# Per-group score run-ahead in the layer 1 attention loop of a two-layer Bass kernel

A Trainium2 kernel in raw Bass, reviewed for correctness before it was run.

## The reference

~~~python
import numpy as np
import jax
import jax.numpy as jnp
def _softmax(x, axis=-1):
    return jax.nn.softmax(x, axis=axis)
def _gelu(x):
    return jax.nn.gelu(x, approximate=True)
def _silu(x):
    return jax.nn.silu(x)
def _sigmoid(x):
    return jax.nn.sigmoid(x)
def _layernorm(x, axis=-1, eps=1e-05):
    m = jnp.mean(x, axis=axis, keepdims=True)
    v = jnp.var(x, axis=axis, keepdims=True)
    return (x - m) / jnp.sqrt(v + eps)
def _scatter_add(tgt, idx, src, axis=0):
    return tgt.at[idx].add(src)
def _segment_sum(src, seg, n):
    return jax.ops.segment_sum(src, seg, n)
kernel_name = 'mk_recurrent_d2_jaxref_r8_0a98ec'
def setup_inputs(seed: int=0):
    np.random.seed(seed)
    _w = jnp.asarray
    def _L0_attn_setup():
        import jax, jax.numpy as jnp
        import numpy as np
        DIM = 256
        N_HEAD = 16
        N_KV_HEAD = 4
        DQK = 128
        DV = DIM // N_HEAD
        N_REP = N_HEAD // N_KV_HEAD
        WIN = 64
        FRONT = 32
        SEQ = 512
        THETA = 10000.0
        def rope_cos_sin(seq_len, dim, theta=THETA):
            inv_freq = 1.0 / theta ** (np.arange(0, dim, 2)[:dim // 2].astype(np.float32) / dim)
            t = np.arange(seq_len, dtype=np.float32)
            ang = np.outer(t, inv_freq)
            return (jnp.asarray(np.cos(ang)), jnp.asarray(np.sin(ang)))
        def apply_rope(x, cos, sin):
            xr = x[..., 0::2]
            xi = x[..., 1::2]
            c = cos[None, :, None, :]
            s = sin[None, :, None, :]
            out_r = xr * c - xi * s
            out_i = xr * s + xi * c
            return jnp.stack([out_r, out_i], axis=-1).reshape(x.shape)
        def build_mask(seq_len, window, front):
            i = jnp.arange(seq_len)[:, None]
            j = jnp.arange(seq_len)[None, :]
            band = (j <= i) & (j > i - window)
            front_ok = (j < front) & (j <= i - window)
            allowed = band | front_ok
            return jnp.where(allowed, 0.0, -jnp.inf).astype(jnp.float32)
        key = jax.random.key(seed)
        ks = jax.random.split(key, 5)
        B = 1
        scale_in = 1.0 / np.sqrt(DIM)
        x = jax.random.normal(ks[0], (B, SEQ, DIM), dtype=jnp.float32)
        wq = jax.random.normal(ks[1], (DIM, N_HEAD * DQK), dtype=jnp.float32) * scale_in
        wk = jax.random.normal(ks[2], (DIM, N_KV_HEAD * DQK), dtype=jnp.float32) * scale_in
        wv = jax.random.normal(ks[3], (DIM, N_KV_HEAD * DV), dtype=jnp.float32) * scale_in
        wo = jax.random.normal(ks[4], (N_HEAD * DV, DIM), dtype=jnp.float32) * scale_in
        return {'x': x, 'wq': wq, 'wk': wk, 'wv': wv, 'wo': wo}
    _L0_attn_in = _L0_attn_setup()
    def _L0_ffn_setup():
        import jax, jax.numpy as jnp
        import numpy as np
        GROUP_SIZE = 64
        def ternary_quant(w_fp32, g=GROUP_SIZE):
            w = w_fp32.astype(jnp.bfloat16)
            w_g = w.reshape(-1, g)
            scale = jnp.clip(jnp.mean(jnp.abs(w_g), axis=-1, keepdims=True), 1e-08, None)
            q = jnp.clip(jnp.round(w_g / scale), -1, 1)
            w_hat = (q * scale).reshape(w.shape)
            return w + jax.lax.stop_gradient(w_hat - w)
        def rms_norm(x):
            eps = jnp.finfo(x.dtype).eps.astype(jnp.float32)
            xf = x.astype(jnp.float32)
            inv = jax.lax.rsqrt(jnp.mean(xf * xf, axis=-1, keepdims=True) + eps)
            return (xf * inv).astype(x.dtype)
        key = jax.random.key(seed)
        k1, k2, k3 = jax.random.split(key, 3)
        B, S, D = (2, 256, 256)
        H = 4 * D
        x = jax.random.normal(k1, (B, S, D), dtype=jnp.float32).astype(jnp.bfloat16)
        w_gate_up = jax.random.normal(k2, (2 * H, D), dtype=jnp.float32) * 0.02
        w_proj = jax.random.normal(k3, (D, H), dtype=jnp.float32) * 0.02
        return {'x': x, 'w_gate_up': w_gate_up, 'w_proj': w_proj}
    _L0_ffn_in = _L0_ffn_setup()
    def _L1_attn_setup():
        import jax, jax.numpy as jnp
        import numpy as np
        HIDDEN = 256
        HEADS = 16
        HEAD_DIM = HIDDEN // HEADS
        B, S = (2, 256)
        key = jax.random.key(seed)
        ks = jax.random.split(key, 9)
        scale = 1.0 / np.sqrt(HIDDEN)
        inp = {'X': jax.random.normal(ks[0], (B, S, HIDDEN), dtype=jnp.float32), 'Wq': jax.random.normal(ks[1], (HIDDEN, HIDDEN), dtype=jnp.float32) * scale, 'bq': jax.random.normal(ks[2], (HIDDEN,), dtype=jnp.float32) * 0.01, 'Wk': jax.random.normal(ks[3], (HIDDEN, HIDDEN), dtype=jnp.float32) * scale, 'bk': jax.random.normal(ks[4], (HIDDEN,), dtype=jnp.float32) * 0.01, 'Wv': jax.random.normal(ks[5], (HIDDEN, HIDDEN), dtype=jnp.float32) * scale, 'bv': jax.random.normal(ks[6], (HIDDEN,), dtype=jnp.float32) * 0.01, 'Wo': jax.random.normal(ks[7], (HIDDEN, HIDDEN), dtype=jnp.float32) * scale, 'bo': jax.random.normal(ks[8], (HIDDEN,), dtype=jnp.float32) * 0.01}
        return inp
    _L1_attn_in = _L1_attn_setup()
    def _L1_ffn_setup():
        import jax, jax.numpy as jnp
        import numpy as np
        key = jax.random.key(seed)
        k1, k2, k3, k4, k5 = jax.random.split(key, 5)
        B, L, H, N = (2, 256, 256, 1024)
        x = jax.random.normal(k1, (B, L, H), dtype=jnp.float32)
        W0 = jax.random.normal(k2, (N, H), dtype=jnp.float32) * (1.0 / np.sqrt(H))
        bias0 = jax.random.normal(k3, (N,), dtype=jnp.float32) * 0.02
        W1 = jax.random.normal(k4, (H, N), dtype=jnp.float32) * (1.0 / np.sqrt(N))
        bias1 = jax.random.normal(k5, (H,), dtype=jnp.float32) * 0.02
        return {'x': x, 'W0': W0, 'bias0': bias0, 'W1': W1, 'bias1': bias1}
    _L1_ffn_in = _L1_ffn_setup()
    _d = {'L0_attn_x': _L0_attn_in['x'], 'L0_attn_wq': _L0_attn_in['wq'], 'L0_attn_wk': _L0_attn_in['wk'], 'L0_attn_wv': _L0_attn_in['wv'], 'L0_attn_wo': _L0_attn_in['wo'], 'L0_ffn_w_gate_up': _L0_ffn_in['w_gate_up'], 'L0_ffn_w_proj': _L0_ffn_in['w_proj'], 'L1_attn_Wq': _L1_attn_in['Wq'], 'L1_attn_bq': _L1_attn_in['bq'], 'L1_attn_Wk': _L1_attn_in['Wk'], 'L1_attn_bk': _L1_attn_in['bk'], 'L1_attn_Wv': _L1_attn_in['Wv'], 'L1_attn_bv': _L1_attn_in['bv'], 'L1_attn_Wo': _L1_attn_in['Wo'], 'L1_attn_bo': _L1_attn_in['bo'], 'L1_ffn_W0': _L1_ffn_in['W0'], 'L1_ffn_bias0': _L1_ffn_in['bias0'], 'L1_ffn_W1': _L1_ffn_in['W1'], 'L1_ffn_bias1': _L1_ffn_in['bias1']}
    _x0 = _d['L0_attn_x']
    _d['L0_attn_x'] = jax.random.normal(jax.random.fold_in(jax.random.key(seed), 1), (4, 512, 256), dtype=_x0.dtype)
    del _x0
    return _d
def reference(L0_attn_x, L0_attn_wq, L0_attn_wk, L0_attn_wv, L0_attn_wo, L0_ffn_w_gate_up, L0_ffn_w_proj, L1_attn_Wq, L1_attn_bq, L1_attn_Wk, L1_attn_bk, L1_attn_Wv, L1_attn_bv, L1_attn_Wo, L1_attn_bo, L1_ffn_W0, L1_ffn_bias0, L1_ffn_W1, L1_ffn_bias1):
    def _L0_attn_ref(x, wq, wk, wv, wo):
        import jax, jax.numpy as jnp
        import numpy as np
        DIM = 256
        N_HEAD = 16
        N_KV_HEAD = 4
        DQK = 128
        DV = DIM // N_HEAD
        N_REP = N_HEAD // N_KV_HEAD
        WIN = 64
        FRONT = 32
        SEQ = 512
        THETA = 10000.0
        def rope_cos_sin(seq_len, dim, theta=THETA):
            inv_freq = 1.0 / theta ** (np.arange(0, dim, 2)[:dim // 2].astype(np.float32) / dim)
            t = np.arange(seq_len, dtype=np.float32)
            ang = np.outer(t, inv_freq)
            return (jnp.asarray(np.cos(ang)), jnp.asarray(np.sin(ang)))
        def apply_rope(x, cos, sin):
            xr = x[..., 0::2]
            xi = x[..., 1::2]
            c = cos[None, :, None, :]
            s = sin[None, :, None, :]
            out_r = xr * c - xi * s
            out_i = xr * s + xi * c
            return jnp.stack([out_r, out_i], axis=-1).reshape(x.shape)
        def build_mask(seq_len, window, front):
            i = jnp.arange(seq_len)[:, None]
            j = jnp.arange(seq_len)[None, :]
            band = (j <= i) & (j > i - window)
            front_ok = (j < front) & (j <= i - window)
            allowed = band | front_ok
            return jnp.where(allowed, 0.0, -jnp.inf).astype(jnp.float32)
        B, S, _ = x.shape
        q = (x @ wq).reshape(B, S, N_HEAD, DQK)
        k = (x @ wk).reshape(B, S, N_KV_HEAD, DQK)
        v = (x @ wv).reshape(B, S, N_KV_HEAD, DV)
        cos, sin = rope_cos_sin(S, DQK)
        q = apply_rope(q, cos, sin)
        k = apply_rope(k, cos, sin)
        q = q.transpose(0, 2, 1, 3)
        k = k.transpose(0, 2, 1, 3)
        v = v.transpose(0, 2, 1, 3)
        k = jnp.repeat(k, N_REP, axis=1)
        v = jnp.repeat(v, N_REP, axis=1)
        mask = build_mask(S, WIN, FRONT)
        scores = jnp.einsum('bhqd,bhkd->bhqk', q, k) / np.sqrt(DQK).astype(np.float32)
        scores = scores + mask[None, None, :, :]
        attn = jax.nn.softmax(scores, axis=-1)
        out = jnp.einsum('bhqk,bhkd->bhqd', attn, v)
        out = out.transpose(0, 2, 1, 3).reshape(B, S, N_HEAD * DV)
        return out @ wo
    def _L0_ffn_ref(x, w_gate_up, w_proj):
        import jax, jax.numpy as jnp
        import numpy as np
        GROUP_SIZE = 64
        def ternary_quant(w_fp32, g=GROUP_SIZE):
            w = w_fp32.astype(jnp.bfloat16)
            w_g = w.reshape(-1, g)
            scale = jnp.clip(jnp.mean(jnp.abs(w_g), axis=-1, keepdims=True), 1e-08, None)
            q = jnp.clip(jnp.round(w_g / scale), -1, 1)
            w_hat = (q * scale).reshape(w.shape)
            return w + jax.lax.stop_gradient(w_hat - w)
        def rms_norm(x):
            eps = jnp.finfo(x.dtype).eps.astype(jnp.float32)
            xf = x.astype(jnp.float32)
            inv = jax.lax.rsqrt(jnp.mean(xf * xf, axis=-1, keepdims=True) + eps)
            return (xf * inv).astype(x.dtype)
        wq_gu = ternary_quant(w_gate_up)
        gu = jnp.einsum('bsd,hd->bsh', x, wq_gu)
        gate, up = jnp.split(gu, 2, axis=-1)
        h = jax.nn.silu(gate) * up
        hn = rms_norm(h)
        wq_p = ternary_quant(w_proj)
        return jnp.einsum('bsh,dh->bsd', hn, wq_p)
    def _L1_attn_ref(X, Wq, bq, Wk, bk, Wv, bv, Wo, bo):
        import jax, jax.numpy as jnp
        import numpy as np
        HIDDEN = 256
        HEADS = 16
        HEAD_DIM = HIDDEN // HEADS
        B, S = (2, 256)
        b, s, _ = X.shape
        Q = X @ Wq + bq
        K = X @ Wk + bk
        V = X @ Wv + bv
        q = Q.reshape(b, s, HEADS, HEAD_DIM).transpose(0, 2, 1, 3)
        k = K.reshape(b, s, HEADS, HEAD_DIM).transpose(0, 2, 1, 3)
        v = V.reshape(b, s, HEADS, HEAD_DIM).transpose(0, 2, 1, 3)
        scores = jnp.einsum('bhqd,bhkd->bhqk', q, k) / np.sqrt(HEAD_DIM)
        attn = jax.nn.softmax(scores, axis=-1)
        out = jnp.einsum('bhqk,bhkd->bhqd', attn, v)
        out = out.transpose(0, 3, 2, 1).reshape(b, s, HEADS * HEAD_DIM)
        return out @ Wo + bo
    def _L1_ffn_ref(x, W0, bias0, W1, bias1):
        import jax, jax.numpy as jnp
        import numpy as np
        B, L, H = x.shape
        X = x.reshape(-1, H).astype(jnp.float16)
        D = jnp.dot(X.astype(jnp.float32), W0.T) + bias0
        D = jax.nn.gelu(D, approximate=False).astype(jnp.float16)
        E = jnp.dot(D.astype(jnp.float32), W1.T) + bias1
        return E.astype(jnp.float16).reshape(B, L, H)
    x = L0_attn_x
    xn = _layernorm(x, axis=-1)
    s = _L0_attn_ref(xn, L0_attn_wq, L0_attn_wk, L0_attn_wv, L0_attn_wo)
    g = _silu(_L0_ffn_ref(xn, L0_ffn_w_gate_up, L0_ffn_w_proj))
    x = x + s * g
    xn = _layernorm(x, axis=-1)
    s = _L1_attn_ref(xn, L1_attn_Wq, L1_attn_bq, L1_attn_Wk, L1_attn_bk, L1_attn_Wv, L1_attn_bv, L1_attn_Wo, L1_attn_bo)
    g = _silu(_L1_ffn_ref(xn, L1_ffn_W0, L1_ffn_bias0, L1_ffn_W1, L1_ffn_bias1))
    x = x + s * g
    return x
_drawn_inputs = setup_inputs
def setup_inputs(seed=0):
    import zlib
    import numpy as np
    out = dict(_drawn_inputs(seed))
    spreads = {}
    factors = {'L1_attn_bq': 64.0,
     'L1_attn_bk': 64.0,
     'L1_attn_bv': 8.0,
     'L1_attn_bo': 8.0,
     'L1_ffn_bias0': 48.151,
     'L1_ffn_bias1': 34.039}
    for name, (base, spread) in spreads.items():
        noise = np.random.default_rng([zlib.crc32(name.encode()), seed]).standard_normal(out[name].shape)
        drawn = base * np.exp(spread * noise) if base else spread * noise
        out[name] = jnp.asarray(drawn.astype(out[name].dtype))
    for name, factor in factors.items():
        out[name] = (out[name] * factor).astype(out[name].dtype)
    return out
~~~

## The kernel before

This version passed the check below.

Parts that the change does not touch are left out, as marked.

~~~python
import numpy as np
import concourse.bass as bass
from concourse import mybir
from contextlib import ExitStack
F32 = mybir.dt.float32
F32R = mybir.dt.float32r
BF16 = mybir.dt.bfloat16
F16 = mybir.dt.float16
ALU = mybir.AluOpType
ACT = mybir.ActivationFunctionType
AX = mybir.AxisListType
P = 128
B, SEQ, DIM = 4, 512, 256
TT = SEQ // P
DC = DIM // P
EPS = 1e-5
NH, NKV, DQK, DV = 16, 4, 128, 16
REP = NH // NKV
WIN, FRONT = 64, 32
SCALE0 = 1.0 / float(np.sqrt(np.float32(DQK)))
WKEYS = WIN + P
UNIT_W = WKEYS + FRONT
MASKED = -1e30
SLOT = 32
DVE1 = DV + 1
HID = 1024
HC = HID // P
GS = 64
EPS_RMS = float(np.finfo(np.float32).eps)
HD = 16
GH = 4
NG = NH // GH
SCALE1 = 1.0 / float(np.sqrt(HD))
DATA_ROWS = 3 * SLOT + HD
MROW = DATA_ROWS
RSQRT = 13
# ... lines 37 to 42 left out
def misc_jobs():
# ... lines 44 to 50 left out
    jobs += [("dup", i) for i in range(4, HC)] + [("mt", 0)]
    for g in range(NG):
        jobs += ([("mt", g + 1)] if g + 1 < NG else []) + [("down", g)]
    jobs += [("wo1", t) for t in range(TT)]
    assert len(jobs) % 3 == 0
    return jobs
FFN_PER_UNIT = [0, 0, 0, 2, 0, 1, 1, 2, 0, 1, 1, 2, 2, 2, 2, 0]
# ... lines 58 to 65 left out
def build(nc, A, out):
    ctx = ExitStack()
    with ctx:
        def sb(name, shape, dt=F32):
            return ctx.enter_context(nc.sbuf_tensor(name, shape, dt))
        def sem(name):
            return ctx.enter_context(nc.semaphore(name))
# ... lines 73 to 97 left out
        X = sb("X", [P, 2, TT, DIM])
# ... lines 99 to 105 left out
        H = sb("H", [P, HC, SEQ])
# ... lines 107 to 119 left out
        KT_AT, Q_AT, SW_AT, SM_AT, PT_AT = 0, 1024, 5120, 6144, 7936
        OT_AT, SQ_AT = 9984, 12032
        REGION = 13056
# ... lines 123 to 127 left out
            if len(dims) == 1:
                return v
            return v.rearrange(f"p ({' '.join(names)}) -> p {' '.join(names)}",
                               **{c: d for c, d in zip(names, dims)})
        kT = cut(KT_AT, 2, SEQ)
        kW = V1[:, :, :, :].rearrange("p t h d -> p (t h d)")[:, 0:(TT - 1) * UNIT_W]\
            .rearrange("p (t k) -> p t k", k=UNIT_W)
        qT = cut(Q_AT, 2, REP, SEQ)
        sw = cut(SW_AT, 2, SEQ)
        Sm = cut(SM_AT, 2, REP, UNIT_W)
        PT = cut(PT_AT, 2, 2, SEQ)
        xn = cut(OT_AT, TT, DIM)
        OT0 = cut(OT_AT, NKV, SEQ)
        sq = cut(SQ_AT, 2, SEQ)
        F = cut(SQ_AT, TT, DIM)
        TE0 = cut(KT_AT, TT, DIM)
        P1 = cut(0, 8, SEQ)
        Tn = cut(4096, 2, HD, GH * (S16 // 2))
        Y = cut(5120, 2, SEQ)
        x16 = cut(6144, SEQ).bitcast(F16).rearrange("p (c n) -> p c n", c=DC)
        TE1 = cut(11008, TT, DIM)
        e16 = F.bitcast(F16)
        stage = cut(7680, 2, 2, SEQ).bitcast(F32R)
        WCOL = 2 * HID * DIM // P + DIM * HID // P
        PIECE = 1024
        NGU, NPIECE = 2 * HID * DIM // P // PIECE, WCOL // PIECE
        PG = PIECE // GS
        TERN_ORDER = [0, 4, 2, 1, 5, 3]
        x_slot1 = X[:, 1, :, :].rearrange("p t d -> p (t d)")
        wp_flat = wpT[:, :, :].rearrange("p c n -> p (c n)")
        w0_flat, w1_flat = (w[:, :, :, :].rearrange("p k a b -> p (k a b)") for w in (w0T, w1T))
        raw_room = [x_slot1, th[:, :, :].rearrange("p t n -> p (t n)"), wp_flat[:, 0:PIECE],
                    wp_flat[:, PIECE:2 * PIECE], x_slot1, wp_flat[:, 0:PIECE]]
        tern_raw = [raw_room[TERN_ORDER.index(i)] for i in range(NPIECE)]
        tern_w, tern_a, tern_s = (
            [w1_flat[:, (3 * k + n) * PIECE:(3 * k + n + 1) * PIECE] for k in range(2)] for n in range(3))
        tern_q = w0_flat
        small = H[:, HC - 1, :]
        tsum = [small[:, 0 + 40 * i:0 + 40 * i + PG] for i in range(NPIECE)]
        tthr = [small[:, 16 + 40 * i:16 + 40 * i + PG] for i in range(NPIECE)]
        tscl = [small[:, 32 + 40 * i:32 + 40 * i + PG // 2].bitcast(BF16) for i in range(NPIECE)]
        ones_rows = H[0:2, HC - 2, :]
        fraw = x_slot1
        N_F = 4
        scratch = nc.dram_tensor("scratch", (2, P, 2, 2, SEQ), F32, kind="Internal").ap()
        bank = [ctx.enter_context(nc.psum_tensor(f"bank{i}", [P, 512], F32)) for i in range(8)]
        s_bank, t_bank, o_bank, m_bank = bank[0:2], bank[2:4], bank[4], bank[5:8]
        jobs = misc_jobs()
        at = {name: n for n, name in enumerate(jobs)}
        misc_full = sig("misc_full", len(jobs))
        L0S, L1S = 2 * NKV * TT, 4 * NH
        s_full = sig("s_full", L0S + L1S)
        L0T = NKV * (2 * TT - 1)
        t_full = sig("t_full", L0T + L1S)
        o_full = sig("o_full", NKV + NG)
        x_loaded = [sig(f"x_loaded{k}", 16) for k in range(2)]
        wrope_loaded = [sig(f"wrope_loaded{k}", 16 * NKV) for k in range(5)]
        NDEAL = 8
        LAG, LEAD, TURN_MAX, SPLIT = 3, 5, 13, 21
        spilled = sig("spilled", 32)
        dealt = [sig(f"dealt{k}", 2 * 16 * NDEAL) for k in range(2)]
        m_loaded = [sig(f"m_loaded{k}", 2 * 32) for k in range(2)]
        out_stored = [sig(f"out_stored{k}", 16 * TT) for k in range(2)]
        ident_loaded = sem("ident_loaded")
        tables_loaded = sem("tables_loaded")
        w_loaded = sem("w_loaded")
        w1_loaded = sem("w1_loaded")
        tern_loaded = [sem(f"tern_loaded{i}") for i in range(NPIECE)]
        fraw_loaded = sem("fraw_loaded")
        kr_ones = sem("kr_ones")
        const_set = sem("const_set")
        ln_step = sig("ln_step", 2 * (2 * TT + RSQRT))
        xn_ready = sig("xn_ready", 2 * TT)
        x1_ready = sig("x1_ready", TT)
        x2_ready = sig("x2_ready", TT)
        xhi_ready = sig("xhi_ready", DC)
        xlo_ready = sig("xlo_ready", DC)
        xnT_ready = sig("xnT_ready", 2 * DC)
        v0_ready = sig("v0_ready", 2)
        cos_done = sig("cos_done", 5 * NKV)
        swap_done = sig("swap_done", 2 * 5 * NKV)
        sin_done = sig("sin_done", 5 * NKV)
        rope_done = sig("rope_done", 5 * NKV)
        kw_ready = sig("kw_ready", TT * NKV)
        mx0_done = sig("mx0_done", NKV * TT * REP)
        nb0_ready = sig("nb0_ready", NKV * TT)
        p0_ready = sig("p0_ready", NKV * TT * REP)
        pt1_ready = sig("pt1_ready", NKV * TT)
        pt2_ready = sig("pt2_ready", NKV * (TT - 1))
        o_step = sig("o_step", 3 * (NKV + NG))
        ot_ready = sig("ot_ready", NKV)
        th_ready = sig("th_ready", HC)
        gate_done = sig("gate_done", HC)
        h_ready = sig("h_ready", HC)
        sq_step = sig("sq_step", 2 * (HC - 1))
        sq_ready = sig("sq_ready", 1)
        fr_step = sig("fr_step", RSQRT)
        f_ready = sig("f_ready", TT)
        te_ready = sig("te_ready", 2 * TT)
        g_ready = sig("g_ready", 2 * TT)
        sg_step = sig("sg_step", 3 * TT)
        hi_ready = sig("hi_ready", 4)
        lo_ready = sig("lo_ready", 4)
        x16_ready = sig("x16_ready", DC)
        v1_ones = sig("v1_ones", 1)
        v1_ready = sig("v1_ready", 2)
        gelu_done = sig("gelu_done", HC)
        mx1_done = sig("mx1_done", 4 * NH)
        nm1_ready = sig("nm1_ready", NG)
        mrhi_ready = sig("mrhi_ready", NG)
        mrlo_ready = sig("mrlo_ready", NG)
        p1_ready = sig("p1_ready", 4 * NH)
        e_ready = sig("e_ready", TT)
        y_ready = sig("y_ready", 2)
        wt_full, wt_freed = sem("wt_full"), sem("wt_freed")
        tern_act = sem("tern_act")
        tern_scaled = sem("tern_scaled")
# ... lines 245 to 285 left out
        TURNS = [0, 1, 4, 5, 2, 3, 6, 7, 8, 9, 10, 11]
        TURN_UNITS = (3, 6)
# ... lines 288 to 295 left out
        def _(sp):
# ... lines 297 to 314 left out
            def deal(b, g):
# ... lines 316 to 319 left out
                for q in range(4):
                    for dst, which, part in ((Qr, 0, q // 2), (Kr, 1, q % 2)):
                        src = scratch[g // 2, p0:p0 + GH * HD, which, part, :]
                        sp.dma_start(dst[q * SLOT:q * SLOT + HD, g % 2, :, :].bitcast(F32),
                                     src.rearrange("(h d) q -> d h q", d=HD))\
                            .then_inc(dealt[g % 2].sem, 16)
            def max_rows(b, g):
                sp.wait_ge(mrhi_ready.sem, mrhi_ready.at(b, g + 1))
# ... lines 328 to 370 left out
            for b in range(B):
                for r in range(5, 5 * NKV):
                    load_wrope(b, r)
                    if b == 0 and r == 9:
                        load_piece(5)
                    if b == 0 and r == 13:
                        load_ffn1(0)
                if b == 0:
# ... lines 379 to 388 left out
                max_rows(b, 0)
                for g in range(1, NG):
                    if g + 1 < NG:
                        deal(b, g + 1)
                    max_rows(b, g)
# ... lines 394 to 398 left out
        def _(pool):
# ... lines 400 to 439 left out
            for b in range(B):
# ... lines 441 to 447 left out
                for s in range(NKV * TT):
                    for r in rope_at(s):
                        rotate(b, r)
                    if b == 0 and s == 3:
                        ternary(TERN_ORDER[4])
                    for kind, i in ffn_at(s - 1) if s else ():
# ... lines 454 to 456 left out
        def _(act):
# ... lines 458 to 555 left out
                    dst = dst.rearrange("p (s q) -> p q s", s=S16)
                nc.scalar.activation(dst, src, ACT.Identity, bias=bqk_sb[:, j:j + 1])\
                    .then_inc(hi_ready.sem, 1)
            for b in range(B):
                xnT_copies(b, 0)
                for r in range(5):
                    swap(b, r)
                if b == 0:
                    prepare(2)
                    act.wait_ge(w_loaded, 16 * N_W)
                for s in range(NKV * TT + 1):
                    if s < NKV * TT:
                        if s % TT == 0:
                            key_windows(b, s // TT)
                        exps(b, s)
                        for r in rope_at(s):
                            swap(b, r)
                        if b == 0 and s in TURN_UNITS:
                            for k in range(6):
                                turned_weights(6 * TURN_UNITS.index(s) + k)
                        for kind, i in ffn_at(s):
                            if kind == "gate":
                                half_tanh(b, i)
                    if s >= 1:
                        second_blocks(b, s - 1)
                    if b == 0 and 1 <= s <= 3:
                        prepare(s + 2)
                    if b == 0 and 8 <= s < 8 + 2 * N_F:
                        split_ffn1((s - 8) // 2, s % 2)
                for t in range(TT):
                    act.wait_ge(f_ready.sem, f_ready.at(b, t + 1))
                    nc.scalar.activation(TE0[:, t, :], F[:, t, :], ACT.Tanh, scale=0.5)\
                        .then_inc(te_ready.sem, 1)
                xnT_copies(b, 1)
                high_part(b, 0)
                high_part(b, 1)
                for i in range(HC):
                    if i == 4:
                        high_part(b, 2)
                        high_part(b, 3)
                    misc_wait(act, b, ("dup", i))
                    nc.scalar.activation(H16[:, i, 0:SEQ], misc(("dup", i))[:, :], ACT.Gelu,
                                         bias=b0_sb[:, i:i + 1]).then_inc(gelu_done.sem, 1)
                def max_high(g):
                    misc_wait(act, b, ("mt", g))
                    nc.scalar.activation(mr[:, 0, :], misc(("mt", g))[0:4 * GH, 0:P], ACT.Copy)\
                        .then_inc(mrhi_ready.sem, 1)
                def half_tanh1(t):
                    act.wait_ge(e_ready.sem, e_ready.at(b, t + 1))
                    nc.scalar.activation(TE1[:, t, :], e16[:, t, 0:DIM], ACT.Tanh, scale=0.5)\
                        .then_inc(te_ready.sem, 1)
                max_high(0)
                for g in range(NG):
                    for i in range(4 * GH):
                        n = 4 * GH * g + i
                        act.wait_ge(t_full.sem, t_full.at(b, L0T + n + 1))
                        nc.scalar.activation(P1[:, n % 8, :], t_bank[n % 2][:, :], ACT.Exp, scale=SCALE1)\
                            .then_inc(p1_ready.sem, 1)
                        if g + 1 < NG and i == TURN_MAX:
                            max_high(g + 1)
                    if g:
                        half_tanh1(g - 1)
                half_tanh1(NG - 1)
        @block.tensor
        def _(pe):
            pe.wait_ge(ident_loaded, 16)
            def turn_weights(k):
                n = TURNS[k]
                pe.wait_ge(tern_ready[0], 3 if k < 6 else NGU)
                if n >= 8:
                    pe.wait_ge(tern_ready[1], NPIECE - NGU)
                if k % 6 < 3:
                    misc_take(pe, 0, jobs[turn_job(k)])
                else:
                    pe.wait_ge(wt_freed, k - 2)
                dst = m_bank[turn_job(k) % 3][:, 0:256].bitcast(BF16)
                for j in range(4):
                    if n < 8:
                        row = (n // 2) * 4 + j
                        src = tern_q[:, row * DIM + (n % 2) * P:row * DIM + (n % 2) * P + P]
                    else:
                        at_ = 2 * HID * DIM // P + (j % 2) * HID + (2 * (n - 8) + j // 2) * P
                        src = tern_q[:, at_:at_ + P]
                    mm = nc.tensor.transpose(dst[:, j * P:(j + 1) * P], src, identb[:, :])
                mm.then_inc(wt_full, 1)
            def turn_rows(b, layer):
                for c in range(DC):
                    name = ("xt", layer, c)
                    misc_take(pe, b, name)
                    for t in range(TT):
                        if c == 0:
                            pe.wait_ge(xn_ready.sem, xn_ready.at(b, layer * TT + t + 1))
                        mm = nc.tensor.transpose(misc(name)[:, t * P:(t + 1) * P],
                                                 xn[:, t, c * P:(c + 1) * P], ident[:, :])
                    misc_done(mm, name)
                pe.wait_ge(xnT_ready.sem, xnT_ready.at(b, (layer + 1) * DC))
            def product(b, name, lhs, width=SEQ):
                misc_take(pe, b, name)
                for c in range(DC):
                    mm = nc.tensor.matmul(misc(name)[:, 0:width], lhs(c), xnT[:, c, :],
                                          start=(c == 0), stop=(c == DC - 1))
                misc_done(mm, name)
            def rope_job(b, r):
                g, i = r // 5, r % 5
                pe.wait_ge(wrope_loaded[i].sem, wrope_loaded[i].at(b, 16 * (g + 1)))
                product(b, ("rope", r), lambda c: wrope[:, i, c, :])
            def values0(b):
                name = ("v0",)
                misc_take(pe, b, name)
                w = NKV * DV
                places = [(0, P, 0, 0)]
                for t in range(1, TT):
                    places += [(t, P, 0, t * P - WIN), (TT - 1 + t, WIN, 0, t * P + WIN),
                               (TT - 1 + t, FRONT, WIN, 0)]
                for tile, m, at, tok in places:
                    for c in range(DC):
                        mm = nc.tensor.matmul(misc(name)[at:at + m, tile * w:(tile + 1) * w],
# ... lines 673 to 715 left out
            def attend0(b, u):
                g, t = u // TT, u % TT
                if t == 0 and (b or g):
                    pe.wait_ge(o_step.sem, o_step.at(b, 3 * (g - 1) + 1 if g else 0))
                if u == 0:
# ... lines 721 to 741 left out
            for b in range(B):
# ... lines 743 to 759 left out
                for s in range(NKV * TT + 2):
                    if s < NKV * TT:
                        scores0(b, s)
                        for r in rope_at(s):
                            rope_job(b, r)
                        if b == 0 and s in TURN_UNITS:
                            first = 6 * TURN_UNITS.index(s)
                            for k in range(6):
# ... lines 768 to 821 left out
                qk_job(3)
                def scores1(g, i):
                    n = 4 * GH * g + i
                    h, t = i // 4, i % 4
                    if n >= 2:
                        pe.wait_ge(mx1_done.sem, mx1_done.at(b, n - 1))
                    else:
                        pe.wait_ge(mx0_done.sem, mx0_done.at(b, NKV * TT * REP))
                    nc.tensor.matmul(s_bank[n % 2][:, :], Qr[0:DATA_ROWS, g % 2, h, t * P:(t + 1) * P],
                                     Kr[0:DATA_ROWS, g % 2, h, :], start=True, stop=True)\
                        .then_inc(s_full.sem, 1)
                def turn_max(g):
                    pe.wait_ge(nm1_ready.sem, nm1_ready.at(b, g + 1))
                    misc_take(pe, b, ("mt", g))
                    misc_done(nc.tensor.transpose(misc(("mt", g))[0:4 * GH, 0:P], nm1[:, g % 2, :],
                                                  ident[:, :]), ("mt", g))
                def scores_turned(g, i):
                    n = 4 * GH * g + i
                    k, h = i // GH, i % GH
                    if n >= 2:
                        pe.wait_ge(p1_ready.sem, p1_ready.at(b, n - 1))
                    else:
                        pe.wait_ge(pt1_ready.sem, pt1_ready.at(b, NKV * TT))
                        pe.wait_ge(pt2_ready.sem, pt2_ready.at(b, NKV * (TT - 1)))
                    nc.tensor.matmul(t_bank[n % 2][:, :], Kr[:, g % 2, h, k * P:(k + 1) * P],
                                     Qr[:, g % 2, h, :], start=True, stop=True)\
                        .then_inc(t_full.sem, 1)
                def attend1(g, i):
                    n = 4 * GH * g + i
                    k, h = i // GH, i % GH
                    pe.wait_ge(p1_ready.sem, p1_ready.at(b, n + 1))
                    if i == 0:
                        pe.wait_ge(o_step.sem, o_step.at(b, 3 * (NKV + g - 1) + 1))
                    mm = nc.tensor.matmul(o_bank[h * SLOT:h * SLOT + DVE1, :], V1[:, k, GH * g + h, :],
                                          P1[:, n % 8, :], start=(k == 0), stop=(k == TT - 1))
                    if i == 4 * GH - 1:
                        mm.then_inc(o_full.sem, 1)
                def down(g, first, last):
                    name = ("down", g)
                    if first == 0:
                        misc_take(pe, b, name)
                    for n in range(first, last):
                        mm = nc.tensor.matmul(misc(name)[:, 0:DIM], H16[:, n % HC, g * P:(g + 1) * P],
                                              w1T[:, n // HC, n % HC, :],
                                              start=(n == 0), stop=(n == 3 * HC - 1))
                    if last == 3 * HC:
                        misc_done(mm, name)
                pe.wait_ge(dealt[0].sem, dealt[0].at(b, 16 * NDEAL))
                for i in range(4 * GH):
                    scores1(0, i)
                    if i % 4 == 3:
                        up1_job(4 + i // 4)
                turn_max(0)
                pe.wait_ge(v1_ones.sem, v1_ones.at(b, 1))
                pe.wait_ge(v1_ready.sem, v1_ready.at(b, 2))
                for g in range(NG):
                    more = g + 1 < NG
                    if more:
                        k = (g + 1) % 2
                        pe.wait_ge(dealt[k].sem, dealt[k].at(b, 16 * NDEAL * ((g + 1) // 2 + 1)))
                        for i in range(LEAD):
                            scores1(g + 1, i)
                    pe.wait_ge(m_loaded[g % 2].sem, m_loaded[g % 2].at(b, 32 * (g // 2) + 32))
                    for i in range(4 * GH + LAG):
                        if i < 4 * GH:
                            scores_turned(g, i)
                        if i == 1 and g:
                            down(g - 1, SPLIT, 3 * HC)
                        if more and i + LEAD < 4 * GH:
                            scores1(g + 1, i + LEAD)
                        if more and i == TURN_MAX:
                            turn_max(g + 1)
                        if i >= LAG:
                            attend1(g, i - LAG)
                    if g == 0:
                        pe.wait_ge(gelu_done.sem, gelu_done.at(b, HC))
                    down(g, 0, SPLIT if more else 3 * HC)
                pe.wait_ge(y_ready.sem, y_ready.at(b, 2))
                for t in range(TT):
                    rows = slice(t * P, (t + 1) * P)
                    token_rows(b, ("wo1", t), lambda c: Y[:, c, rows], lambda c: wo1_sb[:, c, :], 2)
        @block.vector
        def _(dve):
            nc.vector.memset(ones_rows, 1.0).then_inc(const_set, 1)
            nc.vector.memset(ones1[:, :], 1.0).then_inc(const_set, 1)
            nc.vector.memset(V0[:, :, :, DV:DVE1], 1.0).then_inc(const_set, 1)
            nc.vector.memset(o_bank[:, :], 0.0).then_inc(const_set, 1)
            def scales(i):
                n = TERN_ORDER.index(i)
                dve.wait_ge(tern_act, 3 * n + 3)
                for k, link in enumerate((
                        lambda: nc.vector.tensor_reduce(tsum[i], grouped(tern_a[i >= NGU]), AX.X, ALU.add),
                        lambda: nc.vector.tensor_scalar(tscl[i], tsum[i], 1.0 / GS, None, ALU.mult),
                        lambda: nc.vector.tensor_scalar(tscl[i], tscl[i], 1e-8, None, ALU.max),
                        lambda: nc.vector.tensor_scalar(tthr[i], tscl[i], 257.0 / 512.0, None, ALU.mult))):
                    link().then_inc(tern_scaled, 1)
                    dve.wait_ge(tern_scaled, 4 * n + k + 1)
            def quantise(i):
                w, a, s = tern_w[0], tern_a[0], tern_s[0]
                q = tern_q[:, i * PIECE:(i + 1) * PIECE]
                for n, (out_, in0, in1, op) in enumerate((
                        (grouped(a), grouped(a), spread(tthr[i]), ALU.is_gt),
                        (a, a, s, ALU.mult),
                        (grouped(a), grouped(a), spread(tscl[i]), ALU.mult),
                        (a, a, w, ALU.subtract))):
                    nc.vector.tensor_tensor(out_, in0, in1, op).then_inc(tern_step[0], 1)
                    dve.wait_ge(tern_step[0], 4 * turn(i) + n + 1)
                nc.vector.tensor_tensor(q, w, a, ALU.add).then_inc(tern_ready[0], 1)
            def ternary(n):
                i = TERN_ORDER[n]
                scales(i)
                if i < NGU:
                    quantise(i)
                else:
                    a = grouped(tern_a[1])
                    nc.vector.tensor_tensor(a, a, spread(tthr[i]), ALU.is_gt).then_inc(tern_marked, 1)
            def split_ffn1(n, k):
                parts = (w0T, w1T)[n // 2][:, :, :, :].rearrange("p k a b -> p k (a b)")\
                    [:, :, (n % 2) * PIECE:(n % 2 + 1) * PIECE]
                dve.wait_ge(f_part_act, 2 * n + k + 1)
                if k == 1:
                    dve.wait_ge(f_part, 2 * n + 1)
                nc.vector.tensor_tensor((fraw, parts[:, 2, :])[k], fraw, parts[:, k, :], ALU.subtract)\
                    .then_inc(f_part, 1)
            def rsqrt(src, scale, eps, signal, b, base):
                v, h, a = (newton[:, n, :] for n in range(3))
                y, ints = rstd[:, :], lambda ap: ap.bitcast(mybir.dt.int32)
                chain = [
# ... lines 950 to 1056 left out
            def gate_of(b, layer, t, f):
                TE = (TE0, TE1)[layer]
# ... lines 1059 to 1067 left out
            for b in range(B):
# ... lines 1069 to 1081 left out
                for s in range(NKV * TT + 2):
# ... lines 1083 to 1088 left out
                    for kind, i in ffn_at(s) if s < NKV * TT else ():
                        if (b, kind, i) == (0, "up", 0):
                            dve.wait_ge(kr_ones, 16 * 2 * GH)
                        (gate if kind == "gate" else times_up)(b, i)
                    if b == 0 and s in (0, 2, 3, 4):
                        ternary({0: 2, 2: 3, 3: 4, 4: 5}[s])
                    if b == 0 and 8 <= s < 8 + 2 * N_F:
                        split_ffn1((s - 8) // 2, s % 2)
                    if s >= TT + 1 and (s - TT - 1) % TT == 0:
                        outputs0(b, (s - TT - 1) // TT)
                for t in range(TT):
# ... lines 1100 to 1109 left out
                    dve.wait_ge(g_ready.sem, g_ready.at(b, t + 1))
                    nc.vector.tensor_tensor(F[:, t, :], misc(("wo0", t))[:, 0:DIM], TE0[:, t, :], ALU.mult)\
                        .then_inc(sg_step.sem, 1)
                    add_residual(b, t, t + 1, x1_ready)
                    if t:
                        row_stats(b, 1, t - 1)
                row_stats(b, 1, TT - 1)
                layernorm(b, 1)
                nc.vector.memset(V1[:, :, :, HD:DVE1], 1.0).then_inc(v1_ones.sem, 1)
                for c in range(DC):
                    dve.wait_ge(xnT_ready.sem, xnT_ready.at(b, DC + c + 1))
                    nc.vector.tensor_copy(x16[:, c, :], xnT[:, c, :]).then_inc(x16_ready.sem, 1)
                def low_part(j):
                    misc_wait(dve, b, ("qk", j))
                    dve.wait_ge(hi_ready.sem, hi_ready.at(b, j + 1))
                    src, hi, lo = misc(("qk", j))[:, :], stage[:, j % 2, 0, :], stage[:, j % 2, 1, :]
                    if j % 2 == 0:
                        src = src.rearrange("p (q s) -> p q s", s=S16)
                        hi = hi.rearrange("p (s q) -> p q s", s=S16)
                        lo = lo.rearrange("p (s q) -> p q s", s=S16)
                    nc.vector.scalar_tensor_tensor(out=lo, in0=src, scalar=bqk_sb[:, j:j + 1], in1=hi,
                                                   op0=ALU.add, op1=ALU.subtract)\
                        .then_inc(lo_ready.sem, 1)
                low_part(0)
                low_part(1)
                for j in range(2):
                    misc_wait(dve, b, ("v1", j))
                    src = misc(("v1", j))[:, :].rearrange("p (t h d) -> p t h d", t=2, d=HD)
                    bias = bv_bc[:, :].rearrange("p (h d) -> p h d", d=HD).unsqueeze(1)\
                        .broadcast_to([P, 2, NH, HD])
                    nc.vector.tensor_tensor(V1[:, 2 * j:2 * j + 2, :, 0:HD], src, bias, ALU.add)\
                        .then_inc(v1_ready.sem, 1)
                low_part(2)
                low_part(3)
                def maxima(g, i):
                    n = 4 * GH * g + i
                    dve.wait_ge(s_full.sem, s_full.at(b, L0S + n + 1))
                    nc.vector.tensor_reduce(mx1[:, g % 2, i:i + 1], s_bank[n % 2][:, :], AX.X, ALU.max)\
                        .then_inc(mx1_done.sem, 1)
                def negate_max(g):
                    dve.wait_ge(mx1_done.sem, mx1_done.at(b, 4 * GH * (g + 1)))
                    nc.vector.tensor_scalar(nm1[:, g % 2, :], mx1[:, g % 2, :], -1.0, None, ALU.mult)\
                        .then_inc(nm1_ready.sem, 1)
                    misc_wait(dve, b, ("mt", g))
                    dve.wait_ge(mrhi_ready.sem, mrhi_ready.at(b, g + 1))
                    nc.vector.tensor_tensor(mr[:, 1, :], misc(("mt", g))[0:4 * GH, 0:P], mr[:, 0, :],
                                            ALU.subtract).then_inc(mrlo_ready.sem, 1)
                def ffn_rows(t):
                    misc_wait(dve, b, ("down", t))
                    nc.vector.tensor_tensor(e16[:, t, 0:DIM], misc(("down", t))[:, 0:DIM], b1_bc[:, :],
                                            ALU.add).then_inc(e_ready.sem, 1)
                for i in range(4 * GH):
                    maxima(0, i)
                negate_max(0)
                for g in range(NG):
                    if g + 1 < NG:
                        for i in range(4 * GH):
                            maxima(g + 1, i)
                            if g and i == LEAD + 1:
                                ffn_rows(g - 1)
                        negate_max(g + 1)
                    else:
                        ffn_rows(g - 1)
                        if b + 1 < B:
                            layernorm(b + 1, 0)
                    outputs1(b, g)
                    if g == NG - 1:
                        dve.wait_ge(o_step.sem, o_step.at(b, 3 * (NKV + NG)))
                        for k in range(2):
                            nc.vector.transpose(Y[:, k, :], Tn[:, k, :, :].rearrange("p d c -> p (d c)"))\
                                .then_inc(y_ready.sem, 1)
                    if g:
                        gate_of(b, 1, g - 1, e16[:, g - 1, 0:DIM])
                ffn_rows(NG - 1)
                gate_of(b, 1, NG - 1, e16[:, NG - 1, 0:DIM])
                dve.wait_ge(g_ready.sem, g_ready.at(b, 2 * TT))
                for t in range(TT):
                    misc_wait(dve, b, ("wo1", t))
                    nc.vector.tensor_tensor(F[:, t, :], misc(("wo1", t))[:, 0:DIM], bo_bc[:, :], ALU.add)\
                        .then_inc(sg_step.sem, 1)
                    dve.wait_ge(sg_step.sem, sg_step.at(b, TT + 2 * t + 1))
                    nc.vector.tensor_tensor(F[:, t, :], F[:, t, :], TE1[:, t, :], ALU.mult)\
                        .then_inc(sg_step.sem, 1)
                    add_residual(b, t, TT + 2 * t + 2, x2_ready)
def constants():
    inv = 1.0 / 10000.0 ** (np.arange(0, DQK, 2)[:DQK // 2].astype(np.float32) / DQK)
    ang = np.outer(np.arange(SEQ, dtype=np.float32), inv)
    c, s = np.cos(ang).astype(np.float32).T, np.sin(ang).astype(np.float32).T
    i, j = np.arange(P)[:, None], np.arange(P)[None, :]
    first = ((j <= i) & (j > i - WIN)) | ((j < FRONT) & (j <= i - WIN))
    k = np.arange(WKEYS)[None, :] - WIN
    rest = np.concatenate([(k <= i) & (k > i - WIN), np.ones((P, FRONT), bool)], axis=1)
    return {
        "cos": np.concatenate([c, c]), "sin": np.concatenate([-s, s]),
        "mask_first": np.where(first, 0.0, MASKED).astype(np.float32),
        "mask_rest": np.where(rest, 0.0, MASKED).astype(np.float32),
        "ident": np.eye(P, dtype=np.float32),
    }
def kernel(L0_attn_x, L0_attn_wq, L0_attn_wk, L0_attn_wv, L0_attn_wo, L0_ffn_w_gate_up, L0_ffn_w_proj,
           L1_attn_Wq, L1_attn_bq, L1_attn_Wk, L1_attn_bk, L1_attn_Wv, L1_attn_bv, L1_attn_Wo, L1_attn_bo,
           L1_ffn_W0, L1_ffn_bias0, L1_ffn_W1, L1_ffn_bias1):
    import concourse.bacc as bacc
    import ml_dtypes
    from concourse.bass_utils import run_bass_kernel_spmd
    def halves(w):
        return np.asarray(w).reshape(DIM, -1, DQK // 2, 2).transpose(1, 0, 3, 2).reshape(-1, DIM, DQK)
    rope_weights = np.concatenate([halves(L0_attn_wk)[:, None],
                                   halves(L0_attn_wq).reshape(NKV, REP, DIM, DQK)], axis=1)
    rope_weights = rope_weights.reshape(5 * NKV, DIM, DQK)
    wo0 = np.zeros((NKV, REP, SLOT, DIM), np.float32)
    wo0[:, :, :DV] = np.asarray(L0_attn_wo).reshape(NKV, REP, DV, DIM)
    wo1 = np.asarray(L1_attn_Wo).reshape(2, S16 // 2, NG, GH, DIM).transpose(0, 3, 2, 1, 4)
    bq, bk = (np.asarray(v).reshape(2, P) for v in (L1_attn_bq, L1_attn_bk))
    data = {
        "x": L0_attn_x, "wrope": rope_weights, "wv": L0_attn_wv,
        "wo0": wo0.reshape(NKV * P, DIM), "wgu": L0_ffn_w_gate_up, "wp": L0_ffn_w_proj,
        "w1q": L1_attn_Wq, "w1k": L1_attn_Wk, "w1v": L1_attn_Wv, "wo1": wo1.reshape(DIM, DIM),
# ... lines 1227 to 1234 left out
    for name, a in data.items():
        a = np.ascontiguousarray(a)
        arrays["in_" + name] = a
        A[name] = nc.dram_tensor("in_" + name, a.shape, mybir.dt.from_np(a.dtype), kind="ExternalInput").ap()
    out = nc.dram_tensor("out", (B, SEQ, DIM), F32, kind="ExternalOutput").ap()
# ... lines 1240 to 1243 left out
~~~

## The change

In layer 1, PE computes the plain scores of head group g+1 ahead of group g's turned scores, so that VectorE can find the row maxima early. The single run-ahead `LEAD` becomes a tuple `LEADS = (8, 3, 3)`: eight score tiles go out ahead during group 0 and three during groups 1 and 2. The loop also gains the form needed for a zero or negative lead, by moving the wait on `dealt`. VectorE's slot for the down-projection rows is fixed at `i == 7`, so it no longer follows the lead.

~~~diff
--- before.py
+++ after.py
@@ -182,9 +182,9 @@
         o_full = sig("o_full", NKV + NG)
         x_loaded = [sig(f"x_loaded{k}", 16) for k in range(2)]
         wrope_loaded = [sig(f"wrope_loaded{k}", 16 * NKV) for k in range(5)]
         NDEAL = 8
-        LAG, LEAD, TURN_MAX, SPLIT = 3, 5, 13, 21
+        LAG, LEADS, TURN_MAX, SPLIT = 3, (8, 3, 3), 13, 21
         spilled = sig("spilled", 32)
         dealt = [sig(f"dealt{k}", 2 * 16 * NDEAL) for k in range(2)]
         m_loaded = [sig(f"m_loaded{k}", 2 * 32) for k in range(2)]
         out_stored = [sig(f"out_stored{k}", 16 * TT) for k in range(2)]
@@ -610,9 +610,9 @@
                         n = 4 * GH * g + i
                         act.wait_ge(t_full.sem, t_full.at(b, L0T + n + 1))
                         nc.scalar.activation(P1[:, n % 8, :], t_bank[n % 2][:, :], ACT.Exp, scale=SCALE1)\
                             .then_inc(p1_ready.sem, 1)
-                        if g + 1 < NG and i == TURN_MAX:
+                        if g + 1 < NG and i == min(TURN_MAX, 4 * GH - 1):
                             max_high(g + 1)
                     if g:
                         half_tanh1(g - 1)
                 half_tanh1(NG - 1)
@@ -877,19 +877,22 @@
                 for g in range(NG):
                     more = g + 1 < NG
                     if more:
                         k = (g + 1) % 2
-                        pe.wait_ge(dealt[k].sem, dealt[k].at(b, 16 * NDEAL * ((g + 1) // 2 + 1)))
-                        for i in range(LEAD):
+                        if LEADS[g] > 0:
+                            pe.wait_ge(dealt[k].sem, dealt[k].at(b, 16 * NDEAL * ((g + 1) // 2 + 1)))
+                        for i in range(LEADS[g]):
                             scores1(g + 1, i)
                     pe.wait_ge(m_loaded[g % 2].sem, m_loaded[g % 2].at(b, 32 * (g // 2) + 32))
                     for i in range(4 * GH + LAG):
                         if i < 4 * GH:
                             scores_turned(g, i)
                         if i == 1 and g:
                             down(g - 1, SPLIT, 3 * HC)
-                        if more and i + LEAD < 4 * GH:
-                            scores1(g + 1, i + LEAD)
+                        if more and i == -LEADS[g]:
+                            pe.wait_ge(dealt[k].sem, dealt[k].at(b, 16 * NDEAL * ((g + 1) // 2 + 1)))
+                        if more and 0 <= i + LEADS[g] < 4 * GH:
+                            scores1(g + 1, i + LEADS[g])
                         if more and i == TURN_MAX:
                             turn_max(g + 1)
                         if i >= LAG:
                             attend1(g, i - LAG)
@@ -1164,9 +1167,9 @@
                 for g in range(NG):
                     if g + 1 < NG:
                         for i in range(4 * GH):
                             maxima(g + 1, i)
-                            if g and i == LEAD + 1:
+                            if g and i == 7:
                                 ffn_rows(g - 1)
                         negate_max(g + 1)
                     else:
                         ffn_rows(g - 1)
~~~

## The check

The check is the build for the chip, then a run in the instruction-level simulator with its race detector on. The run must end, and the outputs must be finite and agree with the reference within bounds. The ways it can end:

A. it passes
B. a data race: two accesses to the same memory (SBUF, PSUM or DRAM) that nothing orders, a PSUM bank conflict among them
C. a semaphore race: a wait that different increments can meet, or an increment or clear that is not ordered with a wait and can change what the wait sees
D. deadlock or hang: instructions wait on each other for ever, whether the build finds the cycle, the simulator stops, or the run times out
E. NaN or inf turns up in an output or on the way
F. wrong values: finite, but they differ from the reference by more than the check allows
G. a read of memory that was never written or still holds another tile's data, or an access out of bounds
H. the build refuses the kernel: no space, an operand or instruction that the hardware rules do not allow, or a check of the builder such as low-precision accumulation
I. the chip stops the program with an error

## The review, before the run

The change moves PE instructions in one loop and one VectorE step. The main risks are therefore a wait cycle, a missing wait, or an ordering that held only through the old position.

**Coverage of scores1.** For each g < 3, the prologue issues indices 0..LEADS[g]-1. The body issues `i + LEADS[g]` under `0 <= ... < 4 * GH`. Lead 8 gives 0..7, then 8..15 at i = 0..7. Lead 3 gives 0..2, then 3..15 at i = 0..12. Each index appears once and in ascending order, so `s_full` still counts 16 per group and `s_bank[n % 2]` alternates as VectorE expects. `LEADS[g]` is read only where `more` holds, so g = 3 never indexes past the tuple.

**Wait on dealt.** All leads are positive, so the guarded wait runs once before any `scores1(g + 1, ...)`. The second wait, at `i == -LEADS[g]`, is never reached. The values are unchanged: 128 for groups 0 and 1, 256 for groups 2 and 3 within a batch. Group g+1 is dealt into the slot of group g-1, and the use of that slot by both score forms has not moved past the end of loop g-1.

**turn_max, the tightest place.** It runs at i = 13 and blocks PE until `nm1_ready`, which needs all 16 maxima of group g+1. With lead 3, index 15 goes out at i = 12, one trip earlier. Any lead below 3 would rely on the order inside trip 13 or hang. ACT's `min(TURN_MAX, 4 * GH - 1)` is still 13, and exp 13 needs only `scores_turned(g, 13)`, which precedes `turn_max` on PE.

**Lead 8 before m_loaded[0].** `scores1(1, 7)` is n = 23 and waits for 22 maxima, so VectorE must reach `maxima(1, 5)`. It first passes `negate_max(0)`, which needs `("mt", 0)`, already issued by PE, and ACT's `max_high(0)`, which follows only the Gelus. `ffn_rows` is guarded by `if g`. SP's `max_rows(b, 0)` needs only the two `mr` halves. No cycle appears.

**ffn_rows at i == 7, g = 1 and 2.** VectorE stops after `maxima(g + 1, 7)` until `down(g - 1, SPLIT, 3 * HC)` ends at PE trip 1. Before that, PE has issued only indices 0..3, and index 3 needs just `maxima(g + 1, 1)`. PE reaches `down` without needing anything behind `ffn_rows`.

**Group boundary.** `scores1(2, 2)` needs `maxima(2, 0)`, which follows `outputs1(b, 0)`. That waits for `attend1(0, 15)`, already issued. `scores1(3, 2)` also sits behind `gate_of` for row 0, whose tanh follows the exps of group 1 and an `e_ready` already given.

**misc banks.** The order mt1, down0, mt2, down1, mt3, down2, down3 is unchanged, so `misc_full` counts and the rotation of three banks hold. The split down group stays alone in its bank.

**Buffers in flight.**
- `s_bank`: the wait `mx1_done.at(b, n - 1)` still covers the read of n-2.
- `t_bank` and `P1`: the order of `scores_turned` and `attend1` is untouched; `attend1` of n-8 still precedes `scores_turned` n.
- `mr`: the next writers follow `turn_max(g + 1)`, which follows the `m_loaded` wait of group g.
- `nm1`: `negate_max(g + 1)` follows the last `scores1(g + 1)`, which follows `turn_max(g - 1)` on PE.
- `Qr` max rows: `scores1` reads only `0:DATA_ROWS`, and the rows are loaded after `turn_max`.
- `e16`: its writer and readers stay ordered by `misc_wait` and `e_ready`.

**Values.** Operands, dtypes and accumulation order are identical.

The place that deserves the least trust is the one-trip margin between lead 3 and `TURN_MAX`. A smaller doubt is a leftover use of `LEAD` in code not shown, which would stop the build.

Chances: A 94%, B 1.5%, C 0.5%, D 2%, E 0.2%, F 0.5%, G 0.3%, H 0.8%, I 0.2%.

Forecast: A.

## The result

The version passed the check.

## Why

The change only moves when PE issues plain scores and moves one VectorE step. The pass therefore rests on the points below and on nothing else having shifted.

**Every score tile is issued once.** The prologue `for i in range(LEADS[g])` and the body test `0 <= i + LEADS[g] < 4 * GH` meet without gap or overlap. Lead 8 gives indices 0 to 7, then 8 to 15 in trips 0 to 7. Lead 3 gives 0 to 2, then 3 to 15 in trips 0 to 12. `s_full` thus still grows by 16 per group, in the order that `maxima` waits for. `pe.wait_ge(mx1_done.sem, mx1_done.at(b, n - 1))` still holds back each write to `s_bank[n % 2]` until tile n-2 has been reduced.

**`turn_max` comes after the last score.** On PE, lead 3 puts index 15 in trip 12, and `turn_max(g + 1)` follows in trip 13. Lead 2 would put index 15 in trip 13 itself, still ahead of `turn_max` in the body. With lead 1, the code order on PE would be `turn_max` in trip 13, then `scores1` index 15 in trip 14. `turn_max` would wait for `nm1_ready`, which VectorE gives only after the maximum of that later tile, so the program would hang (not run).

**`ffn_rows` at `i == 7` does not close a circle.** It runs only for g = 1 and 2, where the lead is 3. PE's order there is index 3 in trip 0, then `down(g - 1, SPLIT, 3 * HC)` in trip 1, then index 4. Index 3 needs only `maxima(g + 1, 1)`, which VectorE passes well before step 7. Index 7 goes out in trip 4, after `down`.

The fixed 7 does bound the lead. With lead 10 in group 1 or 2, index 10 would stand in trip 0, before `down` in trip 1. It would wait for `maxima(g + 1, 8)`, which on VectorE stands after `ffn_rows`, which waits for `down`. That too would hang (not run). The lead of 8 sits only at g = 0, where `if g and i == 7` skips the step.

**Eight tiles run ahead of `m_loaded[0]`.** The last of them needs 22 maxima, up to `maxima(1, 5)`. On VectorE those of group 1 stand after `negate_max(0)`. That step needs `turn_max(0)`, which PE issued before the prologue, and `max_high(0)`, which on ACT follows the Gelus. The `up1_job` calls that feed the later Gelus also come earlier on PE. SP's `max_rows(b, 0)` first waits for `mrhi_ready`, not for any of the eight tiles; the rest of it is in lines left out.

**Data in flight.** `scores1` reads only `0:DATA_ROWS`, and the maximum rows begin, going by the name, at `MROW = DATA_ROWS`, so loading them does not touch what the early scores read. The wait on `dealt` stays where it was, ahead of the first `scores1(g + 1, ...)`, since all three leads are positive.

Operands and the order of every accumulation are as before, and the version before passed. The pass does not exercise the new wait at `i == -LEADS[g]`, which no positive lead reaches. It also does not show whether the new leads are faster. What `deal` waits for is in lines left out, though the wait on its result did not move.

## On a chip

The pass says nothing about the gain in time, and no timing is shown. On a chip the shared `s_bank` banks depend on the `mx1_done` waits: the Trainium skill's page "PSUM — Partial Sum Buffer" says that two engines in one bank and quadrant at once raise an error and spoil reads. The code keeps those waits as they were, but no chip run is shown.

## The review in hindsight

The forecast was right. The deciding steps were the count of indices per lead, which put index 15 in trip 12 ahead of `turn_max`, and the trace of `ffn_rows` against `down` for g = 1 and 2. The doubt about a leftover `LEAD` is settled by the build having gone through.

One sentence is loose: "VectorE stops after `maxima(g + 1, 7)` until `down(g - 1, SPLIT, 3 * HC)` ends at PE trip 1." With lead 3, index 7 is issued in trip 4, after `down`, so the tile that VectorE has just reduced was itself produced later on PE than `down`. There is normally nothing left to wait for. The conclusion stands either way.

The review worked out the lower limit that `TURN_MAX` sets on the lead, but not the upper limit that the fixed step 7 now sets. A lead of 10 or more in group 1 or 2 would hang, while 9 would still get through that place. The old `LEAD + 1` moved along with the lead; the constant does not.

## What to carry to other kernels

When a run-ahead distance changes, list for each group which index goes out in which trip, and compare it with every blocking step on each engine involved. Such steps can limit the distance from both sides: here `turn_max` sets the least lead and, in groups 1 and 2, the place of `ffn_rows` sets the greatest. When a step tied to the distance becomes a constant, work out the range for which the constant holds, and check which trips use it at all.
